# A change to a kernel

A Trainium2 kernel in raw Bass. Each change is traced through the code before it is run; then its result is given, and at the end why.

## The inputs

From the reference program:

~~~python
kernel_name = 'mk_gnn_resnorm_d1_gnn_r8_9e3543'
~~~

The reference program's inputs, by name, type and shape:

~~~text
x: float32 [384, 1024]
src: int32 [6144]
dst: int32 [6144]
edge_type_5: int32 [6144]
L0_gnn_edge_type_weights: float32 [4]
L0_gnn_wq: float32 [1024, 1024]
L0_gnn_bq: float32 [1024]
L0_gnn_wk: float32 [1024, 1024]
L0_gnn_bk: float32 [1024]
L0_gnn_wv: float32 [1024, 1024]
L0_gnn_bv: float32 [1024]
L0_gnn_wiq: float32 [1024, 1024]
L0_gnn_biq: float32 [1024]
L0_gnn_wik: float32 [1024, 1024]
L0_gnn_bik: float32 [1024]
L0_gnn_wiv: float32 [1024, 1024]
L0_gnn_biv: float32 [1024]
L0_gnn_wo: float32 [1024, 1024]
L0_gnn_bo: float32 [1024]
~~~

## The kernel

This version passes the check below. Parts that the changes do not touch are left out, as marked.

~~~python
from contextlib import ExitStack
import concourse.bass as bass
import numpy as np
from concourse import mybir
F32 = mybir.dt.float32
F32R = mybir.dt.float32r
BF16 = mybir.dt.bfloat16
FP16 = mybir.dt.float16
I32 = mybir.dt.int32
ACT = mybir.ActivationFunctionType
ALU = mybir.AluOpType
AX_X = mybir.AxisListType.X
ds = bass.ds
P = 128
N = 384
NT = N // P
F = 1024
KT = F // P
HEADS = 16
D = F // HEADS
PAIRS = HEADS // 2
HALF = 512
ETYPES = 4
LN_EPS = 1e-5
E = 6144
CHUNKS = E // P
GC = 8
GROUPS = CHUNKS // GC
GE = GC * P
WC = 4
WINDOWS = CHUNKS // WC
BEYOND = float(1 << 18)
RING = 4
L1_TILES = 3 * KT
IV_TILE = L1_TILES
PAIR_TILE = IV_TILE + KT
WO_TILE = PAIR_TILE + 2 * PAIRS
TILES = WO_TILE + KT
LAST_TILES = TILES - RING
SCORE_PLACE = 3
VALUE_PLACE = 3
LEAD = 2
POOL_TILE = PAIR_TILE + LEAD
FIRST_TILES = 2
WARM_UP = 9
START = N + FIRST_TILES * P
HALVES = (slice(0, HALF), slice(HALF, F))
V2_PIECES = [[(2 * n + h, HALVES[h]) for h in range(2)] for n in range(NT)]
OUT_PIECES = [[(6, HALVES[0]), (7, HALVES[1])], [(4, HALVES[0]), (1, HALVES[1])],
              [(3, HALVES[0]), (5, slice(HALF, F - HALF // 2)), (2, slice(F - HALF // 2, F))]]
NEG = -3.0e38
UP = float(1 << 15)
SCALE = 1.0 / 8.0
def gnn_layer(nc, start, x_rows, weights, bias_cols, bias_rows, edge_weights, edge_cols, edge_rows,
              key_rows, mask_cells, out):
    with ExitStack() as ctx:
        def sb(name, shape, dt):
            return ctx.enter_context(nc.sbuf_tensor(name, shape, dt))
        def sem(name):
            return ctx.enter_context(nc.semaphore(name))
        x_hi, x_lo = sb("x_hi", [P, KT, N], F32R), sb("x_lo", [P, KT, N], F32R)
        att_hi, att_lo = x_hi, x_lo
# ... lines 63 to 65 left out
        q_lo, k_lo = h_lo[:, V0:V0 + 2, :], h_lo[:, V0 + 2:V0 + 4, :]
        w_raw = sb("w_raw", [P, RING, F], F32)
        w_hi, w_lo = sb("w_hi", [P, RING, F], F32R), sb("w_lo", [P, RING, F], F32R)
        shared = sb("shared", [P, NT * F + 2 * NT * N], F32)
        v2_flat = shared[:, 0:NT * F]
        v2 = v2_flat.rearrange("p (n f) -> p n f", n=NT)
        vp = sb("vp", [P, 2, NT, 2, 3 * D], BF16)
        v_rest = sb("v_rest", [P, NT, P], F32)
        probs_flat = shared[:, NT * F:NT * F + 2 * NT * N]
        probs = probs_flat.rearrange("p (a n) -> p a n", n=N)
        mask = sb("mask", [P, NT, N], F32)
        ident = sb("ident", [P, P], F32)
        res = sb("res", [P, NT, F], F32)
        scratch = sb("scratch", [P, 3 * 2 * NT * N // 2], F32)
# ... lines 80 to 91 left out
        turned_hi, turned_lo = (p.rearrange("p (h b m q) -> p h b m q", h=2, b=NT, m=NT) for p in planes[1:])
        bcol = sb("bcol", [P, L1_TILES + 2 * PAIRS], F32)
        neg_max, row_sum, row_inv = (sb(n, [P, 2 * NT], F32) for n in ("neg_max", "row_sum", "row_inv"))
        downs = sb("downs", [P, NT], F32)
        stats = sb("stats", [P, NT, 18], F32)
        mean_var = sb("mean_var", [P, NT, 2], F32)
        std = sb("std", [P, NT], F32)
        rstd, shift = sb("rstd", [P, NT], F32), sb("shift", [P, NT], F32)
        h_hi_flat, h_lo_flat = (h[:, :, :].rearrange("p b n -> p (b n)") for h in (h_hi, h_lo))
        plane_lo = [probs_flat[:, 0:NT * N // 2].bitcast(FP16).rearrange("p (b n) -> p b n", b=NT),
                    sb("plane_lo_odd", [P, NT, N], FP16)]
        def w_part(t, s, cols):
            if isinstance(t, int) and t >= LAST_TILES:
                place = slice((t - LAST_TILES) * F + cols.start, (t - LAST_TILES) * F + cols.stop)
                return h_hi_flat[:, place], h_lo_flat[:, place]
            return w_hi[:, s, cols], w_lo[:, s, cols]
        def start_raw(k):
            return shared[:, START * k:START * (k + 1)]
        def x_raw(k):
            return start_raw(k)[:, 0:N]
        def first_raw(k):
            return start_raw(k)[:, N:START].rearrange("p (t c) -> p t c", t=FIRST_TILES)
        def first_part(w, k):
            return w[:, 0:FIRST_TILES, k * P:(k + 1) * P]
# ... lines 116 to 118 left out
        later = res_flat[:, 0:WC * P // 2].bitcast(BF16)
        unread = res_flat[:, GE:2 * GE].bitcast(mybir.dt.uint8).rearrange("p (s e) -> p s e", s=8)
        ew, ew_abs, ew_exp, ew_ln, ew_pos, soft = (
            sb(n, [P, ETYPES], F32) for n in ("ew", "ew_abs", "ew_exp", "ew_ln", "ew_pos", "soft"))
        bank = [ctx.enter_context(nc.psum_tensor(f"bank{i}", [P, HALF], F32)) for i in range(8)]
        acc = bank[6:8]
        layer_acc = bank[4:8]
        score_bank = bank[0:6]
        ROW_TILES = (0, 2, 4, 1, 3, 5)
        att_bank = bank[0]
        def v_pair(a):
            return v2[:, :, ds(a * P, P)].rearrange("p n (h d) -> p n h d", h=2)
        def v_part(par, z):
            return vp[:, par, :, :, z * D:(z + 1) * D]
        raw_loaded = [sem(f"raw_loaded{s}") for s in range(RING)]
        start_loaded = [sem(f"start_loaded{k}") for k in range(KT)]
        small_loaded = sem("small_loaded")
        edges_loaded = sem("edges_loaded")
        scratch_stored = sem("scratch_stored")
        table_made, table_filled = sem("table_made"), sem("table_filled")
# ... lines 139 to 153 left out
        acc_free = sem("acc_free")
        consts = sem("consts")
        consts_dve = sem("consts_dve")
        edge_prep = sem("edge_prep")
        softplus_ln = sem("softplus_ln")
        v2_acc, v2_ready = sem("v2_acc"), sem("v2_ready")
        vp_hi_done, vp_done = sem("vp_hi_done"), sem("vp_done")
        scores_seen = sem("scores_seen")
        scores_ready, masked, exp_done = (sem(n) for n in ("scores_ready", "masked", "exp_done"))
        pv_done = sem("pv_done")
        v_step = sem("v_step")
        inv_ready, plane_hi_done, plane_lo_done = (
            sem(n) for n in ("inv_ready", "plane_hi_done", "plane_lo_done"))
        turned_hi_landed, turned_lo_landed = (
            [sem(f"{n}{h}") for h in range(2)] for n in ("turned_hi_landed", "turned_lo_landed"))
        att_hi_done, att_lo_done = sem("att_hi_done"), sem("att_lo_done")
        res_ready = sem("res_ready")
# ... lines 171 to 178 left out
        def _(sp):
            def ring_tile(s):
                sp.dma_start(w_raw[:, s, :], weights[s, :, :]).then_inc(raw_loaded[s], 16)
            def load_tile(t, s):
                sp.wait_ge(w_hi_done, t - RING + 1)
                if t - RING >= POOL_TILE:
                    sp.wait_ge(w_lo_pool, t - RING + 1 - POOL_TILE)
                else:
                    sp.wait_ge(w_lo_dve, t - RING + 1)
                sp.dma_start(w_raw[:, s, :], weights[ds(t, 1), :, :].rearrange("a p n -> (a p) n"))\
                  .then_inc(raw_loaded[s], 16)
            def load_rows(g, slot):
                sp.dma_start(keyb[:, slot, :], key_rows[ds(g, 1), :].to_broadcast([P, GE]))\
                  .then_inc(rows_loaded, 16)
            def start_block(k):
                sp.dma_start(start_raw(k), start[k, :, :]).then_inc(start_loaded[k], 16)
            def third_tile(h):
                sp.dma_start(w_raw[:, FIRST_TILES, HALVES[h]], weights[FIRST_TILES, :, HALVES[h]])\
                  .then_inc((third_half_loaded, raw_loaded[FIRST_TILES])[h], 16)
# ... lines 198 to 224 left out
            def turn(a, h):
                if a:
                    sp.wait_ge(pv_done, NT * a)
                sp.wait_ge(plane_hi_done, 2 * NT * a + NT * (h + 1))
                sp.dma_start_transpose(turned_hi[:, h, :, :, :].rearrange("p b m q -> p (b m) q"),
                                       plane_hi[:, h, :, :].rearrange("p b n -> p (b n)"))\
                  .then_inc(turned_hi_landed[h], 16)
                sp.wait_ge(plane_lo_done, 2 * NT * a + NT * (h + 1))
                sp.dma_start_transpose(turned_lo[:, h, :, :, :].rearrange("p b m q -> p (b m) q"),
                                       plane_lo[h].rearrange("p b n -> p (b n)"))\
                  .then_inc(turned_lo_landed[h], 16)
# ... lines 236 to 252 left out
            for n in range(NT):
                for h, half in enumerate(HALVES):
                    if n < NT - 1:
                        sp.wait_ge(out_act, 2 * n + h + 1)
                    else:
                        sp.wait_ge((out_dve, out_act)[h], (1, 2 * n + 1)[h])
                    sp.dma_start(out[n * P:(n + 1) * P, half], res[:, n, half]).then_inc(stored, 16)
            sp.wait_ge(stored, 16 * 2 * NT)
        @block.gpsimd
        def _(pool):
            nc.gpsimd.memset(later[:, :], 1.0).then_inc(pool_step, 1)
            nc.gpsimd.memset(ident[:, :], 0.0).then_inc(pool_step, 1)
            pool.wait_ge(pool_step, 2)
            nc.gpsimd.affine_select(out=later[:, :], in_=later[:, :], compare_op=ALU.is_gt, fill=0.0, base=0,
                                    pattern=[[1, WC * P]], channel_multiplier=-1).then_inc(consts, 1)
            nc.gpsimd.affine_select(out=ident[:, :], in_=ident[:, :], compare_op=ALU.not_equal, fill=1.0, base=0,
                                    pattern=[[1, P]], channel_multiplier=-1).then_inc(consts, 1)
            def low_part(t, s):
                pool.wait_ge(w_hi_done, t + 1)
                cols = slice(0, F)
                hi, lo = w_part(t, s, cols)
                nc.gpsimd.tensor_tensor(lo, w_raw[:, s, cols], hi.bitcast(F32), ALU.subtract)\
                    .then_inc(w_lo_pool, 1)
            def low_halves(t, s):
                pool.wait_ge(w_hi_done, t + 1)
                for h, cols in enumerate(HALVES):
                    hi, lo = w_part(t, s, cols)
                    nc.gpsimd.tensor_tensor(lo, w_raw[:, s, cols], hi.bitcast(F32), ALU.subtract)\
                        .then_inc((left_lo_pool, w_lo_pool)[h], 1)
            def v_low(a, par):
                if not (isinstance(a, int) and a == 0):
                    pool.wait_ge(vp_done, a)
                pool.wait_ge(vp_hi_done, a + 1)
                for n in range(NT):
                    ins = nc.gpsimd.tensor_tensor(v_rest[:, n, :].rearrange("p (h d) -> p h d", h=2),
                                                  v_pair(a)[:, n, :, :], v_part(par, 0)[:, n, :, :], ALU.subtract)
                ins.then_inc(v_step, 1)
                rest = v_rest[:, :, :].rearrange("p n (h d) -> p (n h) d", h=2)
                middle, low = (v_part(par, z).rearrange("p n h d -> p (n h) d") for z in (1, 2))
                pool.wait_ge(v_step, 3 * a + 1)
                nc.gpsimd.sem_inc(v_step, 1)
                nc.gpsimd.tensor_copy(middle, rest).then_inc(v_step, 1)
                pool.wait_ge(v_step, 3 * a + 3)
                nc.gpsimd.tensor_tensor(low, rest, middle, ALU.subtract).then_inc(vp_done, 1)
            pool.wait_ge(table_filled, 16)
            pool.wait_ge(values_ready, 1)
            for w in range(WINDOWS):
                if w % (GC // WC) == 0:
                    pool.wait_ge(cells_ready, w // (GC // WC) + 1)
                if w:
                    pool.wait_ge(cells_stored, 16 * WC * w)
                for c in range(WC * w, WC * (w + 1)):
                    nc.gpsimd.indirect_dma_start(
                        out=mask_cells, out_offset=bass.IndirectOffsetOnAxis(ap=cell[:, c:c + 1], axis=0),
                        in_=cell_value[:, c:c + 1], in_offset=None, bounds_check=N * N - 1, oob_is_err=False)\
                        .then_inc(cells_stored, 16)
            pool.wait_ge(cells_stored, 16 * CHUNKS)
            pool.dma_start(mask[:, :, :], mask_cells.rearrange("(t p n) a -> p t (n a)", t=NT, p=P))\
                .then_inc(mask_loaded, 16)
            def step(j, par):
                t = PAIR_TILE + 2 * j
                s0 = (2 * par + LEAD) % RING
                low_part(t + LEAD, s0)
                if isinstance(j, int) and j == 0:
                    pool.wait_ge(res_loaded, 16)
                    pool.wait_ge(bo_loaded, 16)
                    for n in range(NT):
                        nc.gpsimd.tensor_tensor(res[:, n, :], res[:, n, :], bo_row, ALU.add).then_inc(res_ready, 1)
                if not (isinstance(j, int) and j < 1):
                    v_low(j - 1, 1 - par)
                    pool.wait_ge(plane_lo_done, 2 * NT * j)
                if isinstance(j, int) and j == PAIRS - 1:
                    low_halves(t + LEAD + 1, s0 + 1)
                else:
                    low_part(t + LEAD + 1, s0 + 1)
            step(0, 0)
            step(1, 1)
            with pool.Fori(1, PAIRS // 2 - 1) as jj:
                step(2 * jj, 0)
                step(2 * jj + 1, 1)
            step(PAIRS - 2, 0)
            step(PAIRS - 1, 1)
            low_part(WO_TILE + 2, 2)
            v_low(PAIRS - 1, 1)
            pool.wait_ge(plane_lo_done, 2 * NT * PAIRS)
            low_part(WO_TILE + 3, 3)
            for i in range(RING):
                low_part(LAST_TILES + i, i)
        @block.scalar
        def _(act):
            act.dma_start(x_raw(0), start[0, :, 0:N]).then_inc(start_loaded[0], 16)
            for k in (2, 4):
                act.dma_start(start_raw(k), start[k, :, :]).then_inc(start_loaded[k], 16)
            act.wait_ge(consts_dve, 1)
            nc.scalar.activation(std[:, 0:1], zeros[:, 0:1], ACT.Copy)
            def high_part(t, s, raws):
                act.wait_ge(raw_loaded[s], 16 * (raws - 1 if s < FIRST_TILES else raws))
                nc.scalar.activation(w_part(t, s, slice(0, F))[0], w_raw[:, s, :], ACT.Copy).then_inc(w_hi_done, 1)
            def split(t, s, raws):
                act.wait_ge(tile_done, t - RING + 1)
                high_part(t, s, raws)
            def start_high(k):
                act.wait_ge(start_loaded[k] if k else first_w_loaded, 16)
                nc.scalar.activation(first_part(w_hi, k), first_raw(k), ACT.Copy)\
                    .then_inc(*((first_hi, 1) if k < KT - 1 else (w_hi_done, FIRST_TILES)))
                act.wait_ge(start_loaded[k], 16)
                nc.scalar.activation(x_hi[:, k, :], x_raw(k), ACT.Copy).then_inc(x_hi_done, 1)
            def third_high(h):
                act.wait_ge((third_half_loaded, raw_loaded[FIRST_TILES])[h], 16)
                nc.scalar.activation(w_hi[:, FIRST_TILES, HALVES[h]], w_raw[:, FIRST_TILES, HALVES[h]], ACT.Copy)\
                    .then_inc((third_half_hi, w_hi_done)[h], 1)
# ... lines 364 to 370 left out
            nc.scalar.activation(ew_exp[:, :], ew_abs[:, :], ACT.Exp, scale=-1.0).then_inc(act_step, 1)
            act.wait_ge(act_step, 2)
            nc.scalar.activation(ew_ln[:, :], ew_exp[:, :], ACT.Ln, bias=1.0).then_inc(softplus_ln, 1)
            def group(g, first=False):
                for s in range(RING):
                    t = RING * g + s
                    if not (first and s == 0):
                        high_part(t + LEAD, (s + LEAD) % RING, g + 1 + (s + LEAD) // RING)
                    act.wait_ge(tile_done, t + 1)
                    nc.scalar.activation(h_hi[:, ds(t, 1), :].rearrange("p a n -> p (a n)"), layer_acc[s][:, 0:N],
                                         ACT.Identity, bias=bcol[:, ds(t, 1)]).then_inc(acc_hi, 1)
            group(0, first=True)
            with act.Fori(1, GROUPS) as g:
                group(g)
            for t in range(IV_TILE, PAIR_TILE):
                split(t + LEAD, (t + LEAD) % RING, (t + LEAD) // RING + 1)
                if t == IV_TILE + RING:
                    nc.scalar.activation(ew_abs[:, 0:1], zeros[:, 0:1], ACT.Exp)
            def evacuate(t, u, slot, which):
                act.wait_ge(tile_done, t + 1)
                nc.scalar.activation((q_hi, k_hi)[which][:, slot, :], acc[which][:, 0:N],
                                     ACT.Identity, bias=bcol[:, ds(u, 1)]).then_inc(pair_hi, 1)
            def att_high(a):
                act.wait_ge(pv_done, NT * a + NT)
                nc.scalar.activation(att_hi[:, ds(a, 1), :].rearrange("p a n -> p (a n)"), att_bank[:, 0:N],
                                     ACT.Copy, scale=1.0 / UP).then_inc(att_hi_done, 1)
            def v_high(a, par):
                nc.scalar.activation(v_part(par, 0), v_pair(a), ACT.Copy).then_inc(vp_hi_done, 1)
            def exps(a, places):
                for place in places:
                    act.wait_ge(masked, 2 * NT * a + (place + 1))
                    nc.scalar.activation(probs[:, place, :], probs[:, place, :], ACT.Exp,
                                         bias=neg_max[:, place:place + 1], scale=-1.0,
                                         accum_out=row_sum[:, place:place + 1]).then_inc(exp_done, 1)
            def high_planes(a, places):
                for place in places:
                    h, b = divmod(place, NT)
                    if b == 0:
                        if not (isinstance(a, int) and a == 0):
                            act.wait_ge(turned_hi_landed[h], 16 * a)
                        act.wait_ge(inv_ready, 2 * a + (h + 1))
                    nc.scalar.activation(plane_hi[:, h, b, :], probs[:, place, :], ACT.Copy,
                                         scale=row_inv[:, place:place + 1]).then_inc(plane_hi_done, 1)
            def softmax(a, q_tile=None, k_tile=None):
                exps(a, range(0, 4))
                if q_tile is not None:
                    evacuate(*q_tile)
                high_planes(a, (0,))
                exps(a, (4,))
                high_planes(a, (1,))
                exps(a, (5,))
                high_planes(a, range(2, 4))
                if k_tile is not None:
                    evacuate(*k_tile)
                high_planes(a, range(4, 6))
            def step(j, par, first=0):
                t = PAIR_TILE + 2 * j
                a = j - 1
                s0 = (2 * par + LEAD) % RING
                raws = (t + LEAD) // RING + 1 if isinstance(j, int) else first
                attend = not (isinstance(j, int) and j < 1)
                more = not (isinstance(j, int) and j < 2)
                split(t + LEAD, s0, raws)
                if attend:
                    if isinstance(j, int) and a == 0:
                        act.wait_ge(v2_ready, 2 * NT)
                    v_high(a, 1 - par)
                split(t + LEAD + 1, s0 + 1, raws)
                q_tile = (t, L1_TILES + 2 * j, par, 0)
                k_tile = (t + 1, L1_TILES + 1 + 2 * j, par, 1)
                if not attend:
                    evacuate(*q_tile)
                    evacuate(*k_tile)
                elif not more:
                    softmax(a, q_tile, k_tile)
                elif isinstance(j, int) and j == 2:
                    softmax(a, q_tile)
                    evacuate(*k_tile)
                    att_high(j - 2)
                else:
                    softmax(a)
                    evacuate(*q_tile)
                    att_high(j - 2)
                    evacuate(*k_tile)
# ... lines 455 to 469 left out
            for n in range(NT):
                act.wait_ge(var_ready, n + 1)
                nc.scalar.activation(std[:, n:n + 1], mean_var[:, n, 1:2], ACT.Sqrt, bias=LN_EPS)\
                    .then_inc(std_ready, 1)
                act.wait_ge(rstd_ready, n + 1)
                for half in HALVES if n < NT - 1 else HALVES[1:]:
                    nc.scalar.activation(res[:, n, half], res[:, n, half], ACT.Identity, bias=shift[:, n:n + 1],
                                         scale=rstd[:, n:n + 1]).then_inc(out_act, 1)
        @block.vector
        def _(dve):
            steps = [0, 0]
            def then_settle(ins):
                steps[1] += 1
                ins.then_inc(dve_step, 1)
                dve.wait_ge(dve_step, steps[0] + steps[1])
            def new_part(before):
                steps[0], steps[1] = before, 0
            nc.vector.memset(zeros[:, :], 0.0).then_inc(consts_dve, 1)
            nc.vector.memset(mask[:, :, :], NEG).then_inc(acc_free, 2)
            nc.vector.memset(downs[:, :], 1.0 / UP)
            def low_part(t, s):
                dve.wait_ge(w_hi_done, t + 1)
                cols = slice(0, F)
                hi, lo = w_part(t, s, cols)
                nc.vector.tensor_tensor(lo, w_raw[:, s, cols], hi.bitcast(F32), ALU.subtract)\
                    .then_inc(w_lo_dve, 1)
            def start_low(k):
                dve.wait_ge(*((first_hi, k + 1) if k < KT - 1 else (w_hi_done, FIRST_TILES)))
                nc.vector.tensor_tensor(first_part(w_lo, k), first_raw(k), first_part(w_hi, k).bitcast(F32),
                                        ALU.subtract)\
                    .then_inc(*((first_lo, 1) if k < KT - 1 else (w_lo_dve, FIRST_TILES)))
                dve.wait_ge(x_hi_done, k + 1)
                nc.vector.tensor_tensor(x_lo[:, k, :], x_raw(k), x_hi[:, k, :].bitcast(F32),
                                        ALU.subtract).then_inc(x_lo_done, 1)
            def third_low(h):
                dve.wait_ge((third_half_hi, w_hi_done)[h], (1, FIRST_TILES + 1)[h])
                nc.vector.tensor_tensor(w_lo[:, FIRST_TILES, HALVES[h]], w_raw[:, FIRST_TILES, HALVES[h]],
                                        w_hi[:, FIRST_TILES, HALVES[h]].bitcast(F32), ALU.subtract)\
                    .then_inc((third_half_lo, w_lo_dve)[h], 1)
# ... lines 509 to 540 left out
            def count_later(g, slot, chunks):
                for c in chunks:
                    n = P * (WC - c % WC)
                    nc.vector.scalar_tensor_tensor(
                        out=unread[:, c, 0:n],
                        in0=keyb[:, slot, P * c:P * c + n].rearrange("p a e -> p (a e)"),
                        scalar=key[:, ds(GC * g + c, 1)], in1=later[:, 0:n],
                        op0=ALU.is_equal, op1=ALU.mult, accum_out=n_later[:, ds(GC * g + c, 1)]).then_inc(dve_step, 1)
                    steps[1] += 1
            def choose_cells(g):
                mine = ds(GC * g, GC)
                dve.wait_ge(dve_step, steps[0] + steps[1])
                nc.vector.scalar_tensor_tensor(out=cell[:, mine], in0=n_later[:, mine], scalar=BEYOND,
                                               in1=key[:, mine], op0=ALU.mult, op1=ALU.add)\
                    .then_inc(cells_ready, 1)
            def evacuate(t, s):
                dve.wait_ge(acc_hi, t + 1)
                nc.vector.scalar_tensor_tensor(
                    out=h_lo[:, ds(t, 1), :].rearrange("p a n -> p (a n)"), in0=layer_acc[s][:, 0:N],
                    scalar=bcol[:, ds(t, 1)],
                    in1=h_hi[:, ds(t, 1), :].rearrange("p a n -> p (a n)").bitcast(F32),
                    op0=ALU.add, op1=ALU.subtract).then_inc(acc_free, 1)
            dve.wait_ge(small_loaded, 32)
            def group(g, slot):
                t = RING * g
                for s in range(RING):
                    low_part(t + LEAD + s, (LEAD + s) % RING)
                    if s == 0:
                        dve.wait_ge(rows_loaded, 16 * g + 16)
                    count_later(g, slot, range(2 * s, 2 * s + 1))
                    evacuate(t + s, s)
                    count_later(g, slot, range(2 * s + 1, 2 * s + 2))
                choose_cells(g)
# ... lines 574 to 585 left out
            STEPS_PER_GROUP = GC
# ... lines 587 to 591 left out
            def lows(t):
                low_part(t + LEAD, (t + LEAD) % RING)
# ... lines 594 to 596 left out
            for n in range(NT):
                for h in range(2):
# ... lines 599 to 602 left out
                    nc.vector.tensor_tensor(v2[:, n, h * HALF:(h + 1) * HALF], bank[2 * n + h][:, :],
                                            row[:, h * HALF:(h + 1) * HALF], ALU.add).then_inc(v2_ready, 1)
            def evacuate_pair(u, slot, which):
                dve.wait_ge(pair_hi, (u - L1_TILES) + 1)
                nc.vector.scalar_tensor_tensor(
                    out=(q_lo, k_lo)[which][:, slot, :], in0=acc[which][:, 0:N], scalar=bcol[:, ds(u, 1)],
                    in1=(q_hi, k_hi)[which][:, slot, :].bitcast(F32),
                    op0=ALU.add, op1=ALU.subtract).then_inc(acc_free, 1)
            def att_low(a):
                dve.wait_ge(att_hi_done, a + 1)
                att = ds(a, 1)
                nc.vector.scalar_tensor_tensor(
                    out=att_lo[:, att, :].rearrange("p a n -> p (a n)"), in0=att_bank[:, 0:N], scalar=1.0 / UP,
                    in1=att_hi[:, att, :].rearrange("p a n -> p (a n)").bitcast(F32),
                    op0=ALU.mult, op1=ALU.subtract).then_inc(att_lo_done, 1)
            def mask_scores(a, place):
                i = ROW_TILES[place]
                if place == 0 and not (isinstance(a, int) and a == 0):
                    dve.wait_ge(turned_lo_landed[0], 16 * a)
                if place == NT and not (isinstance(a, int) and a == 0):
                    dve.wait_ge(plane_lo_done, 2 * NT * a)
                dve.wait_ge(scores_ready, 2 * NT * a + (i + 1))
                dve.sem_inc(scores_seen, 1)
                nc.vector.tensor_tensor_reduce(out=probs[:, place, :], in0=score_bank[i][:, 0:N],
                                               in1=mask[:, i // 2, :], scale=-SCALE, scalar=3.0e38, op0=ALU.add,
                                               op1=ALU.min, accum_out=neg_max[:, place:place + 1]).then_inc(masked, 1)
            def invert(a, h):
                dve.wait_ge(exp_done, 2 * NT * a + NT * (h + 1))
                cols = slice(NT * h, NT * (h + 1))
                then_settle(nc.vector.tensor_tensor(row_inv[:, cols], row_sum[:, cols], downs[:, :], ALU.mult))
                then_settle(nc.vector.reciprocal(row_inv[:, cols], row_inv[:, cols]))
                dve.sem_inc(inv_ready, 1)
            def low_planes(a, places):
                for place in places:
                    h, b = divmod(place, NT)
                    if b and not h:
                        dve.wait_ge(plane_lo_done, 2 * NT * a + place)
                    if place == NT and not (isinstance(a, int) and a == 0):
                        dve.wait_ge(turned_lo_landed[1], 16 * a)
                    dve.wait_ge(plane_hi_done, 2 * NT * a + (place + 1))
                    nc.vector.scalar_tensor_tensor(out=plane_lo[h][:, b, :], in0=probs[:, place, :],
                                                   scalar=row_inv[:, place:place + 1], in1=plane_hi[:, h, b, :],
                                                   op0=ALU.mult, op1=ALU.subtract).then_inc(plane_lo_done, 1)
            def attention(a, q_tile=None, k_tile=None):
                if isinstance(a, int) and a == 0:
                    dve.wait_ge(mask_loaded, 16)
                    dve.wait_ge(res_ready, NT)
                for place in range(5):
                    mask_scores(a, place)
                invert(a, 0)
                mask_scores(a, 5)
                if q_tile is not None:
                    evacuate_pair(*q_tile)
                low_planes(a, (0, 1))
                invert(a, 1)
                low_planes(a, range(2, 4))
                if k_tile is not None:
                    evacuate_pair(*k_tile)
                low_planes(a, range(4, 6))
            def step(j, par):
                t = PAIR_TILE + 2 * j
                a = j - 1
                more = not (isinstance(j, int) and j < 2)
                q_tile = (L1_TILES + 2 * j, par, 0)
                k_tile = (L1_TILES + 1 + 2 * j, par, 1)
                if isinstance(j, int) and j < 1:
                    evacuate_pair(*q_tile)
                    evacuate_pair(*k_tile)
                elif not more:
                    attention(a, q_tile, k_tile)
                elif isinstance(j, int) and j == 2:
                    attention(a, q_tile)
                    evacuate_pair(*k_tile)
                    att_low(j - 2)
                else:
                    attention(a)
                    evacuate_pair(*q_tile)
                    att_low(j - 2)
                    evacuate_pair(*k_tile)
            SOFTMAX_STEPS = 4
# ... lines 683 to 712 left out
        def _(pe):
            def tile_ready(t, pair_tile=False):
                if pair_tile and not (isinstance(t, int) and t < POOL_TILE):
                    pe.wait_ge(w_lo_pool, t + 1 - POOL_TILE)
                else:
                    pe.wait_ge(w_lo_dve, t + 1)
            def by_outputs(out_ps, s, k, moving_hi, moving_lo):
                cols = slice(k * P, (k + 1) * P)
                pe.matmul(out_ps, w_hi[:, s, cols], moving_hi, start=(k == 0), stop=False)
                pe.matmul(out_ps, w_hi[:, s, cols], moving_lo, start=False, stop=False)
                return pe.matmul(out_ps, w_lo[:, s, cols], moving_hi, start=False, stop=(k == KT - 1))
            def by_nodes(pieces, t, left_hi, left_lo, start, stop):
                last = []
                for i, (left, which) in enumerate(((left_hi, 0), (left_hi, 1), (left_lo, 0))):
                    for b, cols in pieces:
                        ins = pe.matmul(bank[b][:, 0:cols.stop - cols.start], left,
                                        w_part(t, t % RING, cols)[which],
                                        start=(start and i == 0), stop=(stop and i == 2))
                        if i == 2:
                            last.append(ins)
                return last
# ... lines 734 to 738 left out
                def first_products(w, x):
                    for t in range(FIRST_TILES):
                        ins = pe.matmul(layer_acc[t][:, 0:N], w[:, t, cols], x[:, k, :],
                                        start=(k == 0 and w is w_hi and x is x_hi), stop=(k == KT - 1 and x is x_lo))
                        if k == KT - 1 and x is x_lo:
                            ins.then_inc(tile_done, 1)
# ... lines 745 to 784 left out
            def scores(a, par):
                pe.wait_ge(pair_hi, 2 * a + 2)
                pe.wait_ge(acc_free, L1_TILES + 3 + 2 * a)
                for b in range(NT):
                    q = slice(b * P, (b + 1) * P)
                    for left, right in ((q_hi, k_hi), (q_lo, k_hi), (q_hi, k_lo)):
                        if b == 0 and right is k_lo:
                            pe.wait_ge(acc_free, L1_TILES + 4 + 2 * a)
                        for h in range(2):
                            here = slice(h * D, (h + 1) * D)
                            ins = pe.matmul(score_bank[2 * b + h][:, 0:N], left[here, par, q], right[here, par, :],
                                            start=(left is q_hi and right is k_hi), stop=(right is k_lo))
                            if right is k_lo:
                                ins.then_inc(scores_ready, 1)
            def values(a, par):
                pe.wait_ge(vp_done, a + 1)
                if isinstance(a, int) and a == PAIRS - 1:
                    pe.wait_ge(att_lo_done, a)
                else:
                    pe.wait_ge(masked, 2 * NT * a + 2 * NT + 1)
                def products(turned, z, start=False, stop=False):
                    for m in range(NT):
                        for h in range(2):
                            rows = slice(h * D, (h + 1) * D)
                            ins = pe.matmul(att_bank[rows, 0:N].rearrange("p (b q) -> p b q", b=NT),
                                            vp[:, par, m, h, z * D:(z + 1) * D], turned[:, h, :, m, :],
                                            start=(start and m == 0), stop=(stop and m == NT - 1))
                        if stop:
                            ins.then_inc(pv_done, 1)
                for h in range(2):
                    pe.wait_ge(turned_hi_landed[h], 16 * a + 16)
                for z in range(3):
                    products(turned_hi, z, start=(z == 0))
                for h in range(2):
                    pe.wait_ge(turned_lo_landed[h], 16 * a + 16)
                for z in range(2):
                    products(turned_lo, z, stop=(z == 1))
            def step(j, par):
                start = isinstance(j, int) and j < 1
                more = not (isinstance(j, int) and j < 2)
                a = j - 1
                t = PAIR_TILE + 2 * j
                for which in range(2):
                    tile_ready(t + which, pair_tile=True)
                    pe.wait_ge(acc_free, L1_TILES + 2 * j + (which + 1))
                    for k in range(KT):
                        ins = by_outputs(acc[which][:, 0:N], 2 * par + which, k, h_hi[:, which * KT + k, :],
                                         h_lo[:, which * KT + k, :])
                        if k == KT - 1:
                            ins.then_inc(tile_done, 1)
                        if start:
                            continue
                        if which == 0 and k == SCORE_PLACE:
                            if not (isinstance(j, int) and j < 3):
                                pe.wait_ge(att_lo_done, j - 2)
                            if isinstance(a, int) and a == 0:
                                pe.wait_ge(v2_ready, 2 * NT)
                            scores(a, 1 - par)
                            if more and not (isinstance(j, int) and j < 4):
                                values(j - 2, par)
                        if which == 1 and k == VALUE_PLACE and isinstance(j, int) and j == 2:
                            values(0, par)
                    if which == 0 and isinstance(j, int) and j == 3:
                        values(1, par)
# ... lines 849 to 853 left out
            left, right = slice(0, 1), slice(1, 2)
            def project(n, k, pieces=slice(None)):
                if n == 0:
                    if k == 1 and pieces == left:
                        pe.wait_ge(left_lo_pool, 1)
                    else:
                        tile_ready(WO_TILE + k, pair_tile=True)
                    pe.wait_ge(att_lo_done, k + 1)
                cols = slice(n * P, (n + 1) * P)
                return by_nodes(OUT_PIECES[n][pieces], WO_TILE + k, att_hi[:, k, cols], att_lo[:, k, cols],
                                k == 0, k == KT - 1)
# ... lines 865 to 893 left out
_OUT = (N, F)
def kernel(x, src, dst, edge_type_5, L0_gnn_edge_type_weights, L0_gnn_wq, L0_gnn_bq, L0_gnn_wk, L0_gnn_bk,
# ... lines 896 to 899 left out
    def by_out(w):
        return np.asarray(w).reshape(KT, P, KT, P).transpose(0, 3, 2, 1).reshape(KT, P, F)
    def by_in(w):
        return np.asarray(w).T.reshape(KT, P, F)
# ... lines 904 to 924 left out
    args = [nc.dram_tensor(n, v.shape, mybir.dt.from_np(v.dtype), kind="ExternalInput").ap()
            for n, v in arrays.items()]
    key_rows = nc.dram_tensor("key_rows", (GROUPS, GE), F32, kind="Internal").ap()
    mask_cells = nc.dram_tensor("mask_cells", (N * N, 1), F32, kind="Internal").ap()
    out = nc.dram_tensor("out", _OUT, F32, kind="ExternalOutput").ap()
# ... lines 930 to 933 left out
~~~

## The check

Each version is built for the chip and then run in the instruction-level simulator with its race detector on. The run must end, and the outputs must be finite and agree with the reference within bounds. A version can fail by a data race, a semaphore race, a deadlock, NaN or inf, wrong values, a read of memory that it has not written, or a refusal by the build. The simulator fills memory that was never written with NaN and refuses most reads of bytes that still belong to an earlier tile. The race detector takes semaphore waits and drains, with what follows from them, as order. Queue order serves between TensorE's matmuls and transposes, except in the row-tile case below; on another engine it does not order a compute instruction's write after an earlier compute instruction's read, whatever the distance. It also counts as data races, when nothing orders them, two engines on one PSUM bank and 32-partition quadrant, reads included; two matmuls from different row tiles of one tiling mode into one bank and quadrant; and two Pool instructions in which different Q7 cores both read or both write the same 16 partitions, the cores being counted from each operand's start partition. A wait on an engine's compute instruction covers its earlier compute instructions. Most reads of SBUF or PSUM bytes last written under another tensor's name are refused, padding included.

## Change 1, to the kernel above

~~~diff
--- before.py
+++ after.py
@@ -50,6 +50,8 @@
               [(3, HALVES[0]), (5, slice(HALF, F - HALF // 2)), (2, slice(F - HALF // 2, F))]]
 NEG = -3.0e38
 UP = float(1 << 15)
+FULL = float(1 << 15)
+LEAST = 1e-25
 SCALE = 1.0 / 8.0
 def gnn_layer(nc, start, x_rows, weights, bias_cols, bias_rows, edge_weights, edge_cols, edge_rows,
               key_rows, mask_cells, out):
@@ -69,8 +71,10 @@
         shared = sb("shared", [P, NT * F + 2 * NT * N], F32)
         v2_flat = shared[:, 0:NT * F]
         v2 = v2_flat.rearrange("p (n f) -> p n f", n=NT)
-        vp = sb("vp", [P, 2, NT, 2, 3 * D], BF16)
-        v_rest = sb("v_rest", [P, NT, P], F32)
+        vp = sb("vp", [P, 2, 2, NT, P], FP16)
+        v_scale = sb("v_scale", [P, F], F32)
+        back = sb("back", [P, KT], F32)
+        ones = sb("ones", [P, P], BF16)
         probs_flat = shared[:, NT * F:NT * F + 2 * NT * N]
         probs = probs_flat.rearrange("p (a n) -> p a n", n=N)
         mask = sb("mask", [P, NT, N], F32)
@@ -98,8 +102,10 @@
         std = sb("std", [P, NT], F32)
         rstd, shift = sb("rstd", [P, NT], F32), sb("shift", [P, NT], F32)
         h_hi_flat, h_lo_flat = (h[:, :, :].rearrange("p b n -> p (b n)") for h in (h_hi, h_lo))
-        plane_lo = [probs_flat[:, 0:NT * N // 2].bitcast(FP16).rearrange("p (b n) -> p b n", b=NT),
-                    sb("plane_lo_odd", [P, NT, N], FP16)]
+        plane_lo_odd = sb("plane_lo_odd", [P, NT, N], FP16)
+        plane_lo = [probs_flat[:, 0:NT * N // 2].bitcast(FP16).rearrange("p (b n) -> p b n", b=NT), plane_lo_odd]
+        v_size = [probs_flat[:, F:F + HALF].bitcast(BF16), probs_flat[:, F + HALF:2 * F].bitcast(BF16),
+                  plane_lo_odd[:, :, :].rearrange("p b n -> p (b n)")[:, 0:F].bitcast(BF16)]
         def w_part(t, s, cols):
             if isinstance(t, int) and t >= LAST_TILES:
                 place = slice((t - LAST_TILES) * F + cols.start, (t - LAST_TILES) * F + cols.stop)
@@ -122,14 +128,15 @@
             sb(n, [P, ETYPES], F32) for n in ("ew", "ew_abs", "ew_exp", "ew_ln", "ew_pos", "soft"))
         bank = [ctx.enter_context(nc.psum_tensor(f"bank{i}", [P, HALF], F32)) for i in range(8)]
         acc = bank[6:8]
+        size_bank = bank[4:6]
         layer_acc = bank[4:8]
         score_bank = bank[0:6]
         ROW_TILES = (0, 2, 4, 1, 3, 5)
         att_bank = bank[0]
         def v_pair(a):
-            return v2[:, :, ds(a * P, P)].rearrange("p n (h d) -> p n h d", h=2)
+            return v2[:, :, ds(a * P, P)]
         def v_part(par, z):
-            return vp[:, par, :, :, z * D:(z + 1) * D]
+            return vp[:, par, z, :, :]
         raw_loaded = [sem(f"raw_loaded{s}") for s in range(RING)]
         start_loaded = [sem(f"start_loaded{k}") for k in range(KT)]
         small_loaded = sem("small_loaded")
@@ -157,11 +164,12 @@
         edge_prep = sem("edge_prep")
         softplus_ln = sem("softplus_ln")
         v2_acc, v2_ready = sem("v2_acc"), sem("v2_ready")
-        vp_hi_done, vp_done = sem("vp_hi_done"), sem("vp_done")
+        sizes_made, sums_done, sums_read = sem("sizes_made"), sem("sums_done"), sem("sums_read")
+        scales_made, back_made = sem("scales_made"), sem("back_made")
+        v_scaled, vp_hi_done, vp_done = sem("v_scaled"), sem("vp_hi_done"), sem("vp_done")
         scores_seen = sem("scores_seen")
         scores_ready, masked, exp_done = (sem(n) for n in ("scores_ready", "masked", "exp_done"))
         pv_done = sem("pv_done")
-        v_step = sem("v_step")
         inv_ready, plane_hi_done, plane_lo_done = (
             sem(n) for n in ("inv_ready", "plane_hi_done", "plane_lo_done"))
         turned_hi_landed, turned_lo_landed = (
@@ -279,21 +287,14 @@
                     hi, lo = w_part(t, s, cols)
                     nc.gpsimd.tensor_tensor(lo, w_raw[:, s, cols], hi.bitcast(F32), ALU.subtract)\
                         .then_inc((left_lo_pool, w_lo_pool)[h], 1)
+            def scale_values(a):
+                for n in range(NT):
+                    mine = v2[:, n, ds(a * P, P)]
+                    ins = nc.gpsimd.tensor_tensor(mine, mine, v_scale[:, ds(a * P, P)], ALU.mult)
+                ins.then_inc(v_scaled, 1)
             def v_low(a, par):
-                if not (isinstance(a, int) and a == 0):
-                    pool.wait_ge(vp_done, a)
                 pool.wait_ge(vp_hi_done, a + 1)
-                for n in range(NT):
-                    ins = nc.gpsimd.tensor_tensor(v_rest[:, n, :].rearrange("p (h d) -> p h d", h=2),
-                                                  v_pair(a)[:, n, :, :], v_part(par, 0)[:, n, :, :], ALU.subtract)
-                ins.then_inc(v_step, 1)
-                rest = v_rest[:, :, :].rearrange("p n (h d) -> p (n h) d", h=2)
-                middle, low = (v_part(par, z).rearrange("p n h d -> p (n h) d") for z in (1, 2))
-                pool.wait_ge(v_step, 3 * a + 1)
-                nc.gpsimd.sem_inc(v_step, 1)
-                nc.gpsimd.tensor_copy(middle, rest).then_inc(v_step, 1)
-                pool.wait_ge(v_step, 3 * a + 3)
-                nc.gpsimd.tensor_tensor(low, rest, middle, ALU.subtract).then_inc(vp_done, 1)
+                nc.gpsimd.tensor_tensor(v_part(par, 1), v_pair(a), v_part(par, 0), ALU.subtract).then_inc(vp_done, 1)
             pool.wait_ge(table_filled, 16)
             pool.wait_ge(values_ready, 1)
             for w in range(WINDOWS):
@@ -318,8 +319,16 @@
                     pool.wait_ge(bo_loaded, 16)
                     for n in range(NT):
                         nc.gpsimd.tensor_tensor(res[:, n, :], res[:, n, :], bo_row, ALU.add).then_inc(res_ready, 1)
+                if isinstance(j, int) and j == 1:
+                    pool.wait_ge(scales_made, 1)
+                    scale_values(0)
+                    scale_values(1)
+                elif not (isinstance(j, int) and j < 1):
+                    if isinstance(j, int) and j == 2:
+                        v_low(0, 0)
+                    v_low(j - 1, 1 - par)
+                    scale_values(j)
                 if not (isinstance(j, int) and j < 1):
-                    v_low(j - 1, 1 - par)
                     pool.wait_ge(plane_lo_done, 2 * NT * j)
                 if isinstance(j, int) and j == PAIRS - 1:
                     low_halves(t + LEAD + 1, s0 + 1)
@@ -393,8 +402,12 @@
             def att_high(a):
                 act.wait_ge(pv_done, NT * a + NT)
                 nc.scalar.activation(att_hi[:, ds(a, 1), :].rearrange("p a n -> p (a n)"), att_bank[:, 0:N],
-                                     ACT.Copy, scale=1.0 / UP).then_inc(att_hi_done, 1)
+                                     ACT.Copy, scale=back[:, ds(a, 1)]).then_inc(att_hi_done, 1)
+            def size(n):
+                act.wait_ge(v2_ready, 2 * n + 2)
+                nc.scalar.activation(v_size[n], v2[:, n, :], ACT.Abs).then_inc(sizes_made, 1)
             def v_high(a, par):
+                act.wait_ge(v_scaled, a + 1)
                 nc.scalar.activation(v_part(par, 0), v_pair(a), ACT.Copy).then_inc(vp_hi_done, 1)
             def exps(a, places):
                 for place in places:
@@ -430,10 +443,16 @@
                 raws = (t + LEAD) // RING + 1 if isinstance(j, int) else first
                 attend = not (isinstance(j, int) and j < 1)
                 more = not (isinstance(j, int) and j < 2)
+                if not attend:
+                    size(0)
                 split(t + LEAD, s0, raws)
-                if attend:
-                    if isinstance(j, int) and a == 0:
-                        act.wait_ge(v2_ready, 2 * NT)
+                if not attend:
+                    for n in range(1, NT):
+                        size(n)
+                if isinstance(j, int) and j == 2:
+                    act.wait_ge(back_made, 1)
+                    v_high(0, 0)
+                if more:
                     v_high(a, 1 - par)
                 split(t + LEAD + 1, s0 + 1, raws)
                 q_tile = (t, L1_TILES + 2 * j, par, 0)
@@ -487,6 +506,7 @@
             nc.vector.memset(zeros[:, :], 0.0).then_inc(consts_dve, 1)
             nc.vector.memset(mask[:, :, :], NEG).then_inc(acc_free, 2)
             nc.vector.memset(downs[:, :], 1.0 / UP)
+            nc.vector.memset(ones[:, :], 1.0)
             def low_part(t, s):
                 dve.wait_ge(w_hi_done, t + 1)
                 cols = slice(0, F)
@@ -608,11 +628,28 @@
                     out=(q_lo, k_lo)[which][:, slot, :], in0=acc[which][:, 0:N], scalar=bcol[:, ds(u, 1)],
                     in1=(q_hi, k_hi)[which][:, slot, :].bitcast(F32),
                     op0=ALU.add, op1=ALU.subtract).then_inc(acc_free, 1)
+            def value_sums():
+                dve.wait_ge(sums_done, 1)
+                for k in range(KT):
+                    col = k * P % HALF
+                    ins = nc.vector.scalar_tensor_tensor(
+                        out=v_scale[:, k * P:(k + 1) * P], in0=size_bank[k * P // HALF][:, col:col + P],
+                        scalar=LEAST, in1=ident[:, :], op0=ALU.max, op1=ALU.mult, accum_out=back[:, k:k + 1])
+                then_settle(ins)
+                nc.vector.tensor_scalar(back[:, :], back[:, :], 1.0 / (FULL * UP), None, ALU.mult)\
+                    .then_inc(back_made, 1)
+                for h, half in enumerate(HALVES):
+                    ins = nc.vector.tensor_scalar(v_scale[:, half], size_bank[h][:, :], LEAST, 1.0 / FULL, ALU.max,
+                                                  ALU.mult)
+                ins.then_inc(sums_read, 1)
+            def value_scales():
+                dve.wait_ge(sums_read, 1)
+                nc.vector.reciprocal(v_scale[:, :], v_scale[:, :]).then_inc(scales_made, 1)
             def att_low(a):
                 dve.wait_ge(att_hi_done, a + 1)
                 att = ds(a, 1)
                 nc.vector.scalar_tensor_tensor(
-                    out=att_lo[:, att, :].rearrange("p a n -> p (a n)"), in0=att_bank[:, 0:N], scalar=1.0 / UP,
+                    out=att_lo[:, att, :].rearrange("p a n -> p (a n)"), in0=att_bank[:, 0:N], scalar=back[:, att],
                     in1=att_hi[:, att, :].rearrange("p a n -> p (a n)").bitcast(F32),
                     op0=ALU.mult, op1=ALU.subtract).then_inc(att_lo_done, 1)
             def mask_scores(a, place):
@@ -667,7 +704,9 @@
                 k_tile = (L1_TILES + 1 + 2 * j, par, 1)
                 if isinstance(j, int) and j < 1:
                     evacuate_pair(*q_tile)
+                    value_sums()
                     evacuate_pair(*k_tile)
+                    value_scales()
                 elif not more:
                     attention(a, q_tile, k_tile)
                 elif isinstance(j, int) and j == 2:
@@ -807,18 +846,23 @@
                         for h in range(2):
                             rows = slice(h * D, (h + 1) * D)
                             ins = pe.matmul(att_bank[rows, 0:N].rearrange("p (b q) -> p b q", b=NT),
-                                            vp[:, par, m, h, z * D:(z + 1) * D], turned[:, h, :, m, :],
+                                            vp[:, par, z, m, rows], turned[:, h, :, m, :],
                                             start=(start and m == 0), stop=(stop and m == NT - 1))
                         if stop:
                             ins.then_inc(pv_done, 1)
                 for h in range(2):
                     pe.wait_ge(turned_hi_landed[h], 16 * a + 16)
-                for z in range(3):
+                for z in range(2):
                     products(turned_hi, z, start=(z == 0))
                 for h in range(2):
                     pe.wait_ge(turned_lo_landed[h], 16 * a + 16)
-                for z in range(2):
-                    products(turned_lo, z, stop=(z == 1))
+                products(turned_lo, 0, stop=True)
+            def sum_sizes():
+                pe.wait_ge(sizes_made, NT)
+                for n in range(NT):
+                    for b, half in zip(size_bank, HALVES):
+                        ins = pe.matmul(b[:, :], ones[:, :], v_size[n][:, half], start=(n == 0), stop=(n == NT - 1))
+                ins.then_inc(sums_done, 1)
             def step(j, par):
                 start = isinstance(j, int) and j < 1
                 more = not (isinstance(j, int) and j < 2)
@@ -833,12 +877,15 @@
                         if k == KT - 1:
                             ins.then_inc(tile_done, 1)
                         if start:
+                            if which == 1 and k == 0:
+                                sum_sizes()
                             continue
                         if which == 0 and k == SCORE_PLACE:
                             if not (isinstance(j, int) and j < 3):
                                 pe.wait_ge(att_lo_done, j - 2)
                             if isinstance(a, int) and a == 0:
                                 pe.wait_ge(v2_ready, 2 * NT)
+                                pe.wait_ge(sums_read, 1)
                             scores(a, 1 - par)
                             if more and not (isinstance(j, int) and j < 4):
                                 values(j - 2, par)
~~~

### Trace

1. Hunks, in order.
- Constants FULL = 2^15 and LEAST = 1e-25.
- `vp` becomes FP16 [P,2,2,NT,P]. `v_rest` goes; `v_scale`, `back` and `ones` arrive.
- `v_size` aliases `probs_flat` 1024:1536 and 1536:2048, and `plane_lo_odd`.
- `size_bank` is banks 4 and 5; `v_pair` and `v_part` change layout.
- Semaphores: `v_step` goes; `sizes_made`, `sums_done`, `sums_read`, `scales_made`, `back_made` and `v_scaled` arrive.
- Pool: `scale_values` is new, `v_low` is shorter, pair 0 moves to step 2.
- ACT: `size`, `v_high` waits `v_scaled`, `att_high` scales by `back`.
- DVE: `ones` memset, `value_sums`, `value_scales`, `att_low` with `back`.
- PE: `products` indices, two value parts, `sum_sizes`, one added wait.

2. Shapes and space. Each `probs_flat` piece is 512 fp32 = 1024 bf16. `plane_lo_odd` has 3*384 = 1152 fp16, of which 1024 are used. ACT writes each piece before PE reads it, under the names `shared` and `plane_lo_odd`. Space changes by 3072 - 4608 - 1536 + 4096 + 32 + 256 = +1312 bytes per partition. The growth is small and the total is partly left out.

3. Are the aliased bytes free at step 0? `start_raw(6)` and `start_raw(7)` cover shared 3840:5120, so they overlap both pieces. Their readers feed `x_lo_done` and the first tiles, long before `v2_ready`. The definitions of `row` and `bo_row` are left out. DVE's `wait_ge(res_ready, NT)` before `mask_scores` suggests that a bias row sits somewhere in `probs`. The new pieces avoid 0:1024, although the third would fit there. This remains a residual risk and no finding.

4. When are they overwritten? `mask_scores(0, place)` writes probs places 2 to 5 over them after `scores_ready`. PE issues `sum_sizes` in step 0 and scores in step 1, and the wait on a score matmul covers the earlier PE reads. `plane_lo_odd` is written by `low_planes` later still. Ordered.

5. Banks 4 and 5. They last held v2 sums, since `bank[2 * n + h]` with n = 2 gives 4 and 5, read by DVE with `v2_ready` reaching 6. ACT `size(2)` waits 2*2+2 = 6, and PE waits `sizes_made` 3, so PE writes after those reads. DVE reads the banks after `sums_done`. PE puts scores there only after `pe.wait_ge(sums_read, 1)`, whose increment is on the last of the DVE reads. The open group in bank 7 is not touched by `start=(n == 0)` in banks 4 and 5, because the Trainium skill's PSUM page makes the clearing per bank and quadrant. No conflict.

6. Can step 0 lock? ACT runs size(0), split(PAIR_TILE+2), size(1), size(2), split(PAIR_TILE+3), then both evacuations. PE finishes tile PAIR_TILE, does k = 0 of the next, and waits `sizes_made` 3. ACT's first split needs `tile_done` PAIR_TILE-1. The second needs PAIR_TILE, which PE has given before its wait. PE's second `acc_free` wait is 24+2 = 26, met by the memset's 2 and 24 evacuations. DVE takes q (`pair_hi` 1), then `sums_done`, then k. Nothing in this chain waits backwards.

7. DVE inside `value_sums`. Eight instructions write `v_scale` blocks and `back` columns; `then_settle(ins)` on the last covers all. The `back` rescale and the two `v_scale` overwrites follow that wait. The reciprocal waits `sums_read`. `ident` comes from Pool: the DVE wait on `consts` may be in left-out lines, so its place is not seen, though the rest of the edge work uses the Pool constants far earlier. `ones` is written before every later DVE increment, and PE's `sizes_made` wait follows `v2_ready`; ordered.

8. Does the extra settle shift `dve_step` counts? It adds 1 in step 0. `steps[1]` records it, and attention 0's waits include it. The loop bases passed to `new_part` are left out; if derived from `steps`, they follow. SOFTMAX_STEPS = 4 still equals two inverts of two settles each. The base itself cannot be checked here.

9. `v2` scaled in place. Pool waits `scales_made`, which follows `sums_done` and therefore every `size` read. v_scaled: step 1 gives 2 (pairs 0 and 1), step 2 gives 3, step 7 gives 8. `v_high(a)` waits a+1. At j = 2 it needs 1 and 2, both given in Pool step 1 before its plane wait. At j = 4 `v_high(3)` needs 4, given at the end of `scale_values(3)` in Pool step 3. The last needs 8. Columns of different pairs are disjoint. All Pool operands start at partition 0, so the cores keep their partitions.

10. Could moving pair 0 to step 2 stall? Pool step 1 waits `plane_lo_done` 6, from attention 0, which needs no `vp`. PE first needs `vp_done` 1 in step 2, which = 1, k = 3. Pool step 2 does `low_part(PAIR_TILE+6)`, `v_low(0,0)`, `v_low(1,1)`. ACT step 2 supplies w_hi after `tile_done` PAIR_TILE+3, where 3 counts tiles through the first of step 1's two plus one; both exist before PE step 2 blocks. `back_made` is from step 0. No cycle.

11. Reuse of `vp` after two pairs, with Pool's `vp_done` wait removed. That wait guarded `v_rest`, now gone. `v_high(2,0)` runs at j = 3 after `att_high(0)` at j = 2, which waited `pv_done` 3. In the middle, `v_high(4,0)` at j = 5 follows `att_high(2)` at j = 4 with `pv_done` 9. `v_high(7,1)` follows `att_high(5)` at j = 7. `v_low` follows by `vp_hi_done`. The write cannot meet PE's reads.

12. `back` readers. ACT waits `back_made` before `att_high(0)`. DVE `att_low` waits `att_hi_done`, which follows ACT's wait on `back_made`, so the same-engine read has its semaphore order. Both operands are [P,1] fp32, legal for either engine.

13. Arithmetic. The ones matmul puts each feature's sum over 384 nodes on all rows; `ident` picks element p, so `back[p,k]` belongs to feature kP+p, the row of `att_bank` for pair k. v is multiplied by 2^15/sum and probabilities by 2^15; `back` = sum/2^30 undoes both. |v| is at most the sum up to bf16 rounding, so scaled values stay near 32768*(1+2^-8), below fp16's limit. LEAST/FULL is about 3e-30, its reciprocal finite; 1e-25/2^30 is about 1e-34, normal. Two fp16 parts hold about 22 bits and the dropped low-by-low product is tiny. `vp[:, par, z, m, rows]` selects the head's 64 columns, as `rows` does for the output. z = 0 starts; `products(turned_lo, 0, stop=True)` closes and increments `pv_done` three times, as its waits expect.

14. Weighing. No printed line gives a fault. The riskiest new access is the `size_bank` reuse by scores, closed by `pe.wait_ge(sums_read, 1)`. What remains open is the left-out placement of the bias rows, the bases of `dve_step`, and the space total. The forecast is a pass.

Verdict before the run: it passes the check (chance of passing: 76 in 100).

### Result

The version read memory that it had not written, or went out of bounds.

~~~text
RuntimeError: Attempt to read data for sbuf tensor vp (id: 14) accessed memory that's uninitialized
~~~

## Trying a fix

The message names only `vp`: some of its bytes are read before any write. Pool's printed calls are `step(0, 0)`, `step(1, 1)`, `with pool.Fori(1, PAIRS // 2 - 1) as jj:` and the last two steps. Pairs 2 to 5 therefore get a loop expression as `j`, and the added `if isinstance(j, int) and j == 2:` is never true. `v_low(0, 0)` is never emitted, so `vp[:, 0, 1]` stays unwritten. `v_low(1, 1)` gives the first `vp_done`, which meets the wait of `values(0, par)`, and `products(turned_hi, 1)` reads it. The last pair would also lack its `vp_done` 8. Step 10 took the call as made. A repair can emit it once between steps 1 and 2; just before the loop does so without peeling iterations. The branch `j == 1` is reached with an integer.

~~~diff
--- before.py
+++ after.py
@@ -325,6 +325,4 @@
                     scale_values(1)
                 elif not (isinstance(j, int) and j < 1):
-                    if isinstance(j, int) and j == 2:
-                        v_low(0, 0)
                     v_low(j - 1, 1 - par)
                     scale_values(j)
@@ -337,4 +335,5 @@
             step(0, 0)
             step(1, 1)
+            v_low(0, 0)
             with pool.Fori(1, PAIRS // 2 - 1) as jj:
                 step(2 * jj, 0)
~~~

`vp_done` now counts pairs 0 to 7 in order, and `vp[:, 0, 1]` is written before its first read. Pool waits `vp_hi_done` 1 before `low_part(PAIR_TILE + 6, 0)`. ACT reaches `v_high(0, 0)` after splitting that tile, whose load needs `w_lo_pool` 1, and `v_scaled` 2 is already given, so no cycle appears. Space is unchanged. The main remaining risk is a hidden second fault, such as the left-out `dve_step` bases missing the added settle. A pass is likelier. Chance of passing: 77 in 100.

The patched version passed the check.

The pass confirms that the one missing call was the fault; it was not run on a chip. The patch cures it. `low_part(PAIR_TILE + 6, 2)` now waits behind `vp_hi_done` 1. ACT's own step calls are among the left-out lines, so that ACT calls step 2 with an integer and emits `v_high(0, 0)` is not seen there; the pass agrees with it. The forecast's slot 0 is wrong: `s0 = (2 * par + LEAD) % RING` gives 2. "Pairs 2 to 5" should read steps 2 to 5, whose `v_low(j - 1, 1 - par)` handles pairs 1 to 4.

## Why change 1 failed

A Python test such as `isinstance(j, int) and j == 2` is decided while the program is emitted. It holds only for a step that the same engine calls with that integer; in this kernel the loop expressions from `Fori` never meet it, whatever value they take at run time. The rule comes from the code, and the check refuses unwritten reads like this matmul's. Before the change `v_low(j - 1, 1 - par)` ran at every step from 1 on, so the integer `step(1, 1)` wrote pair 0's middle and low parts and raised `vp_done` for it.

A chip would be harmed too: pair 0 would multiply by leftover SBUF bytes. Later `values(7)` would wait `vp_done` 8 with only 7 increments, so PE would wait for ever (not run).

The trace in hindsight. Step 10 went wrong. It states "Pool step 2 does `low_part(PAIR_TILE+6)`, `v_low(0,0)`, `v_low(1,1)`", taking the source text for emitted instructions. Counting `vp_done` increments from the emitted calls gives 7 against the last wait of 8, which exposes it at once.

Step 11 checked the reuse of `vp` but never asked who first writes each half. Step 2 checked first writers for `v_size`, not for the reshaped `vp`. Step 14 then found no fault in the printed lines, which is false. Step 1 had already listed "pair 0 moves to step 2" for Pool, where the emitted code drops pair 0's `v_low` altogether. The `v_scaled` counts in step 9 hold, since `scale_values(j)` stands outside the dead test. The patched version leaves those counts as they were.

To carry over. When a change adds a branch on `isinstance(j, int) and j == c`, check for each engine separately that it calls step `c` with an integer, outside its hardware loop. Then count the semaphore increments actually emitted against the last wait.
